# A change to a kernel

A Trainium2 kernel in raw Bass. Each change is traced through the code before it is run; then its result is given, and at the end why.

## The inputs

From the reference program:

~~~python
kernel_name = 'mk_gnn_ffn_d2_gnn_r32_12fd2e'
~~~

The reference program's inputs, by name, type and shape:

~~~text
x: float32 [3125, 256]
src: int32 [50000]
dst: int32 [50000]
L0_gnn_W1: float32 [256, 256]
L0_gnn_b1: float32 [256]
L0_gnn_W2: float32 [256, 256]
L0_gnn_b2: float32 [256]
L0_ffn_W_fx: float32 [256, 512]
L0_ffn_b_fx: float32 [512]
L0_ffn_W_x: float32 [256, 512]
L0_ffn_b_x: float32 [512]
L0_ffn_W_slice: float32 [64, 64]
L0_ffn_b_slice: float32 [64]
L0_ffn_W_q: float32 [64, 64]
L0_ffn_W_k: float32 [64, 64]
L0_ffn_W_v: float32 [64, 64]
L0_ffn_W_out: float32 [512, 256]
L0_ffn_b_out: float32 [256]
L0_ffn_temperature: float32 [1, 8, 1, 1]
L1_gnn_Wq: float32 [256, 256]
L1_gnn_bq: float32 [256]
L1_gnn_Wk: float32 [256, 256]
L1_gnn_bk: float32 [256]
L1_gnn_Wv: float32 [256, 256]
L1_gnn_bv: float32 [256]
L1_gnn_Wp: float32 [256, 256]
L1_gnn_bp: float32 [256]
L1_gnn_ln_g: float32 [256]
L1_gnn_ln_b: float32 [256]
L1_gnn_W1: float32 [1024, 256]
L1_gnn_b1: float32 [1024]
L1_gnn_W2: float32 [256, 1024]
L1_gnn_b2: float32 [256]
L1_ffn_router_w: float32 [32, 256]
L1_ffn_router_b: float32 [32]
L1_ffn_W1: float32 [32, 256, 64]
L1_ffn_b1: float32 [32, 64]
L1_ffn_W2: float32 [32, 64, 256]
L1_ffn_b2: float32 [32, 256]
~~~

## The kernel

This version passes the check below. Parts that the changes do not touch are left out, as marked.

~~~python
from contextlib import ExitStack
import numpy as np
import concourse.bass as bass
from concourse import mybir
F32 = mybir.dt.float32
BF16 = mybir.dt.bfloat16
I32 = mybir.dt.int32
U32 = mybir.dt.uint32
ALU = mybir.AluOpType
ACT = mybir.ActivationFunctionType
AX = mybir.AxisListType.X
P = 128
NODES = 3125
EDGES = 50000
C = 256
KC = C // P
TILES = -(-NODES // P)
ROWS = TILES * P
# ... lines 19 to 26 left out
ADD_LAG = 8
SPREAD_LAG = 2
PAD_DST = ROWS
U = 4
SUMW = C + 1
H0, D0, G0 = 8, 64, 64
INNER = H0 * D0
H1, D1 = 8, 32
ACCW = C + H1
MLP = 4 * C
MC = MLP // P
EXPERTS, HID = 32, C // 4
EC = EXPERTS * HID // P
EPS = 1e-5
def early(t, n):
    return isinstance(t, int) and t < n
def late(t, count, n):
    return isinstance(t, int) and t >= count - n
def pipeline(eng, count, unroll, stages, begin=None):
# ... lines 46 to 54 left out
    last = count // unroll
# ... lines 56 to 62 left out
def landed(t, slot, unroll):
    return (t - slot) * (16 // unroll) + 16
class Chain:
    def __init__(self, eng, sem, start, length):
        self.eng, self.sem, self.start, self.length, self.n = eng, sem, start, length, 0
    def __call__(self, ins):
        ins.then_inc(self.sem, 1)
# ... lines 70 to 72 left out
def chain(eng, sem, length, at=0):
    return lambda t: Chain(eng, sem, length * t + at, length)
WEIGHTS = ["l0_w1t", "l0_w2t", "l0_fx", "l0_slice_out", "l1_qt", "l1_kvt", "l1_pt", "l1_w1t", "l1_w2t",
           "router_t", "moe_w1", "moe_b1", "moe_w2", "moe_b2", "w_slice", "w_q", "w_k", "w_v", "b_fx_row",
           "l1_b1", "ln_g", "ln_b"]
# ... lines 78 to 85 stand in the diff
            return nc.dram_tensor(name, shape, F32, kind="Internal").ap()
        step_src_dram = dram("step_sources", (STEP_TABLE, P))
        kv_dram = dram("kv_rows", (ROWS, 2 * C))
        sums_dram = [dram(f"first_end_sums{u}", (ROWS + P, SUMW)) for u in range(U)]
        wt_dram = dram("slice_weights_t", (TILES, P, INNER))
# ... lines 91 to 97 stand in the diff
            eng.wait_ge(signal, value)
            carry_waits(eng)
        bank = [ctx.enter_context(nc.psum_tensor(f"bank{i}", [P, 512], F32)) for i in range(8)]
        x = sb("x", [P, TILES, C])
        acc = sb("acc", [P, TILES * ACCW])
        q_tab = sb("q_tab", [P, TILES * C])
        ident = sb("ident", [P, P])
        iota_row = sb("iota_row", [P, P])
        ones = sb("ones", [P, P])
# ... lines 107 to 113 left out
        bias = {name: sb("b_" + name, [P, a[name].shape[1]]) for name in BIASES}
        slice_out = sb("slice_out", [P, INNER // P, C])
        b1_mlp = sb("b1_mlp", [P, MC])
        w_logits = sb("w_logits", [P, KC, INNER])
        b_logits = sb("b_logits", [P, INNER])
        moe_mask = sb("moe_mask", [EXPERTS, EXPERTS * HID], BF16)
        countdown = sb("countdown", [P, EXPERTS])
# ... lines 121 to 125 left out
        def normalize_stages(i):
            stats_ready, rstd_ready, pool_chain = norm_sems[i]
            base = norms_before[i]
            norms_before[i] += TILES
            def pool_stage(pool):
                def body(t, u):
                    rs = rstd[:, i, u % 2:u % 2 + 1]
                    fence(pool, stats_ready, base + t + 1)
                    pool.tensor_scalar(rs, mean_var[:, i, u % 2, 1:2], EPS, None, ALU.add).then_inc(pool_chain, 1)
                    pool.wait_ge(pool_chain, base + t + 1)
# ... lines 136 to 142 left out
            def apply(dve, row, out, t, u, out_ready):
                dve.wait_ge(stats_ready, base + t + 1)
                dve.wait_ge(rstd_ready, base + t + 1)
# ... lines 146 to 157 left out
        with ExitStack() as scope:
            def sc(name, shape, dt=F32):
                return scope.enter_context(nc.sbuf_tensor(name, shape, dt))
# ... lines 161 to 165 left out
            tile_end, tile_no = sc("tile_end", [P, TILES - 1]), sc("tile_no", [P, TILES - 1])
# ... lines 167 to 176 left out
            def _(sp):
# ... lines 178 to 181 left out
                for name in BIASES:
                    sp.dma_start(bias[name][:], a[name].broadcast_to((P, a[name].shape[1]))).then_inc(s_w, 16)
# ... lines 184 to 261 left out
        s_xn, s_xt, s_xtc = sem("a_xn_ready"), sem("a_xn_transposed"), sem("a_xnt_copied")
        s_mm, s_added = sem("a_product_ready"), sem("a_added")
        s_nchain, s_addchain = sem("a_norm_chain"), sem("a_add_chain")
        s_kept, s_zeroed = sem("a_xn_kept"), sem("a_mean_tables_zeroed")
        with ExitStack() as scope:
            def sc(name, shape, dt=F32):
                return scope.enter_context(nc.sbuf_tensor(name, shape, dt))
# ... lines 269 to 278 left out
            def _(sp):
                sp.dma_start(w_xt[:], a["w_xt"]).then_inc(s_wx, 16)
                sp.dma_start(b_x[:], a["b_x"]).then_inc(s_wx, 16)
                for table in sums_dram:
                    sp.dma_start(table.rearrange("(t p) w -> p t w", p=P),
                                 q_tab[:, 0:SUMW].unsqueeze(1).broadcast_to((P, TILES + 1, SUMW))).then_inc(s_zeroed, 16)
                sp.wait_ge(s_zeroed, 16 * U)
            @block.gpsimd
            def _(pool):
                pipeline(pool, TILES, 2, [(0, pool_norm(pool))])
# ... lines 289 to 309 left out
                link(dve.tensor_tensor(bias["b1"][:], bias["b1"][:], bias["b2"][:], ALU.add))
                dve.wait_ge(s_fold, 2 * KC + 2)
                def row_of(t):
                    return x[:, bass.ds(t, 1), :].rearrange("p a c -> p (a c)")
# ... lines 314 to 318 left out
                def add(t, u):
                    dve.wait_ge(s_mm, t + 1)
                    row = x[:, bass.ds(t, 1), :].rearrange("p a c -> p (a c)")
                    link = Chain(dve, s_addchain, t, 1)
                    link(dve.tensor_tensor(row, row, bank[6 + u][:, 0:C], ALU.add))
                    dve.tensor_tensor(row, row, bias["b1"][:], ALU.add).then_inc(s_added, 1)
# ... lines 325 to 328 left out
            def _(act):
                def copy(t, u):
                    act.wait_ge(s_xt, t + 1)
                    if not early(t, 2):
                        act.wait_ge(s_mm, t - 1)
                    act.copy(xnt[:, u, :], bank[4 + u][:, 0:C]).then_inc(s_xtc, 1)
                def keep(t, u):
                    act.wait_ge(s_xn, t + 1)
                    act.copy(acc[:, bass.ds(t * ACCW, C)], xn[:, u, :]).then_inc(s_kept, 1)
                pipeline(act, TILES, 2, [(1, keep), (1, copy)])
                act.wait_ge(s_kept, TILES)
# ... lines 340 to 353 left out
                def turn_rows(t, u):
                    pe.wait_ge(s_xn, t + 1)
                    if not early(t, 2):
                        pe.wait_ge(s_xtc, t - 1)
                    for k in range(KC):
                        mm = pe.transpose(bank[4 + u][:, k * P:(k + 1) * P], xn[:, u, k * P:(k + 1) * P], ident[:])
                    mm.then_inc(s_xt, 1)
# ... lines 361 to 370 left out
        G = STEP_UNROLL
# ... lines 372 to 376 left out
        s_add = [sem(f"m_rows_added{u}") for u in range(U)]
        with ExitStack() as scope:
            def sc(name, shape, dt=F32):
                return scope.enter_context(nc.sbuf_tensor(name, shape, dt))
# ... lines 381 to 419 left out
                def add(s, u):
                    if not early(s, U):
                        pool.wait_ge(s_add[u % U], landed(s, u % U, U) - 16)
                    pool.wait_ge(s_target, s + 1)
                    fence(pool, s_total, s + 1)
                    pool.indirect_dma_start(out=sums_dram[u % U], in_=total[:, u % U, :], in_offset=None,
                                            out_offset=bass.IndirectOffsetOnAxis(ap=target[:, u:u + 1], axis=0),
                                            compute_op=ALU.add).then_inc(s_add[u % U], 16)
# ... lines 428 to 486 left out
        s_xn, s_xt, s_xtc = sem("b_xn_ready"), sem("b_xn_transposed"), sem("b_xnt_copied")
        s_log, s_shift, s_exp, s_wgt = sem("b_logits_ready"), sem("b_shifted"), sem("b_exp_ready"), sem("b_weights_ready")
        s_wsum, s_u, s_wt, s_wtc = sem("b_weights_summed"), sem("b_sliced"), sem("b_weights_transposed"), sem("b_wt_copied")
        s_c0, s_c1, s_c2, s_c3 = sem("b_mean_chain"), sem("b_norm_chain"), sem("b_shift_chain"), sem("b_weigh_chain")
        s_init, s_added = sem("b_zeroed"), sem("b_added")
        s_store = [sem(f"b_wt_stored{u}") for u in range(2)]
        s_load = [sem(f"b_sums_landed{u}") for u in range(2)]
        wsum = sb("wsum", [P, INNER])
        with ExitStack() as scope:
            def sc(name, shape, dt=F32):
                return scope.enter_context(nc.sbuf_tensor(name, shape, dt))
# ... lines 498 to 509 left out
                def load(t, u):
                    if not early(t, 2):
                        sp.wait_ge(s_mean, t - 1)
                    for i, table in enumerate(sums_dram):
                        sp.dma_start(sums[:, u % 2, i, :], table.rearrange("(t p) w -> p t w", p=P)[:, bass.ds(t, 1), :]
                                     ).then_inc(s_load[u % 2], 16)
                def store(t, u):
                    sp.wait_ge(s_wtc, t + 1)
                    sp.dma_start(wt_rows[:, bass.ds(t, 1), :], wt[:, u % 2:u % 2 + 1, :]).then_inc(s_store[u % 2], 16)
# ... lines 519 to 546 left out
                def row_of(t):
                    return x[:, bass.ds(t, 1), :].rearrange("p a c -> p (a c)")
# ... lines 549 to 644 left out
            def sc(name, shape, dt=F32):
                return scope.enter_context(nc.sbuf_tensor(name, shape, dt))
# ... lines 647 to 673 left out
                def link(ins):
                    ins.then_inc(s_cv, 1)
                    count[0] += 1
                    dve.wait_ge(s_cv, count[0])
# ... lines 678 to 715 left out
            def _(act):
                act.wait_ge(s_cv, C_SUB)
                act.activation(prob[:], prob[:], ACT.Exp).then_inc(s_ca, 1)
# ... lines 719 to 761 left out
            def _(sp):
                sp.wait_ge(s_cv, C_LAST)
                pairs = attended.rearrange("p (m two) c -> p two m c", two=2)
                for half in range(2):
                    sp.dma_start(slice_out[half * G0:(half + 1) * G0, :, :], pairs[:, half, :, :]).then_inc(s_pack, 16)
                sp.wait_ge(s_pack, 32)
        pool_norm, measure, apply = normalize_stages(0)
        s_o, s_xn, s_xt, s_xtc = sem("d_slices_ready"), sem("d_xn_ready"), sem("d_xn_transposed"), sem("d_xnt_copied")
        s_qkv, s_q, s_kv = sem("d_products_ready"), sem("d_queries_kept"), sem("d_kv_ready")
        s_c1, s_zero, s_added = sem("d_norm_chain"), sem("d_acc_zeroed"), sem("d_added")
        s_load = [sem(f"d_wt_landed{u}") for u in range(2)]
        s_store = [sem(f"d_kv_stored{u}") for u in range(2)]
        with ExitStack() as scope:
            def sc(name, shape, dt=F32):
                return scope.enter_context(nc.sbuf_tensor(name, shape, dt))
# ... lines 777 to 781 left out
            def _(sp):
                def load(t, u):
                    if not early(t, 2):
                        sp.wait_ge(s_o, t - 1)
                    sp.dma_start(wt[:, u:u + 1, :], wt_rows[:, bass.ds(t, 1), :]).then_inc(s_load[u], 16)
                pipeline(sp, TILES, 2, [(0, load)])
            @block.gpsimd
            def _(pool):
                pool.memset(acc[:], 0.0).then_inc(s_zero, 1)
                pipeline(pool, TILES, 2, [(1, pool_norm(pool))])
                pool.wait_ge(s_zero, 1)
            @block.vector
            def _(dve):
                def keep(t, u):
                    dve.wait_ge(s_qkv, t + 1)
                    dve.tensor_tensor(q_tab[:, bass.ds(t * C, C)], bank[4 + u][:, 0:C], bias["bq"][:], ALU.add
                                      ).then_inc(s_q, 1)
                    if not early(t, 2):
                        dve.wait_ge(s_store[u], landed(t, u, 2) - 16)
                    dve.tensor_tensor(kv[:, u, :], bank[6 + u][:], bias["bkv"][:], ALU.add).then_inc(s_kv, 1)
                def row_of(t):
                    return x[:, bass.ds(t, 1), :].rearrange("p a c -> p (a c)")
# ... lines 804 to 823 left out
                def store(t, u):
                    act.wait_ge(s_kv, t + 1)
                    act.dma_start(kv_rows[:, bass.ds(t, 1), :], kv[:, u:u + 1, :]).then_inc(s_store[u], 16)
# ... lines 827 to 858 left out
        s_idx, s_oh, s_oht, s_ohc = sem("e_index_ready"), sem("e_onehot_ready"), sem("e_onehot_transposed"), sem("e_oht_copied")
        s_qe, s_prod, s_clip, s_exp = sem("e_queries_spread"), sem("e_product_ready"), sem("e_scores_clipped"), sem("e_exp_ready")
        s_msg, s_sum, s_acc, s_c = sem("e_message_ready"), sem("e_sum_ready"), sem("e_accumulated"), sem("e_scores_ready")
        Q = SLOTS // 2
        G = STEP_UNROLL
        PAIRS, PG = STEPS_RUN // 2, G // 2
        s_land = [sem(f"e_kv_landed{u}") for u in range(Q)]
        with ExitStack() as scope:
            def sc(name, shape, dt=F32):
                return scope.enter_context(nc.sbuf_tensor(name, shape, dt))
# ... lines 869 to 892 left out
            def _(act):
# ... lines 894 to 898 left out
                def copy_onehot_t(q, u):
# ... lines 900 to 902 left out
                    act.copy(onehot_t[:, u % 2, :], bank[u % 2][:, 0:2 * P]).then_inc(s_ohc, 1)
                def fetch_index(q, u):
                    u %= Q
                    if not early(q, Q):
                        fence(act, s_land[u], pair_landed(q, u) - 32)
                    act.copy(index[:, u, :], src_step[:, bass.ds(2 * q, 2)]).then_inc(s_idx, 1)
                pipeline(act, PAIRS, PG, [(0, fetch_index), (2, exponent), (0, copy_onehot_t)])
            @block.vector
            def _(dve):
                heads = "p i (h d) -> p i h d"
                offsets = [None] * G
                def load_offsets(i, v):
                    if v == 0:
                        offsets[:] = nc.values_load_multi_w_load_instructions(
                            acc_off[0:1, bass.ds(2 * i, G)], engines=(mybir.EngineType.DVE,), min_val=0,
                            max_val=(TILES - 1) * ACCW)[1]
                def make_onehot(q, u):
                    if not early(q, Q):
                        dve.wait_ge(s_sum, 2 * (q - (Q - 1)))
                    dve.tensor_tensor(onehot[:, u % Q, :, :], iota_row[:].unsqueeze(1).broadcast_to((P, 2, P)),
                                      dst_step[:, bass.ds(2 * q, 2)].unsqueeze(2).broadcast_to((P, 2, P)),
                                      ALU.is_equal).then_inc(s_oh, 1)
                def product(q, u):
                    dve.wait_ge(s_qe, q + 1)
                    dve.wait_ge(s_land[u % Q], pair_landed(q, u % Q))
                    if not early(q, 1):
                        dve.wait_ge(s_c, q)
                    dve.scalar_tensor_tensor(out=prod, in0=bank[2 + u % 2][:].rearrange("p (i c) -> p i c", i=2),
                                             scalar=float(D1) ** -0.5, in1=kv[:, u % Q, :, 0:C],
                                             op0=ALU.mult, op1=ALU.mult).then_inc(s_prod, 1)
                def scores(q, u):
                    dve.wait_ge(s_prod, q + 1)
                    dve.tensor_reduce(score[:, u % 2, :, :], prod.rearrange(heads, h=H1), AX, ALU.add).then_inc(s_c, 1)
# ... lines 936 to 945 left out
                def accumulate(q, u):
                    for i in range(2):
# ... lines 948 to 950 left out
                        row = acc[:, bass.ds(offsets[(2 * u + i + ADD_LAG) % G], ACCW)]
                        dve.tensor_tensor(row, row, bank[4 + 2 * (u % 2) + i][:, 0:ACCW], ALU.add).then_inc(s_acc, 1)
# ... lines 953 to 956 left out
            def _(pe):
                offsets = [None] * G
                def load_offsets(i, v):
                    offsets[2 * v:2 * v + 2] = nc.values_load_multi_w_load_instructions(
                        q_off[0:1, bass.ds(2 * i, 2)], engines=(mybir.EngineType.PE,), min_val=0,
                        max_val=(TILES - 1) * C)[1]
# ... lines 963 to 969 left out
                def spread_queries(q, u):
# ... lines 971 to 973 left out
                    for i in range(2):
                        mm = pe.matmul(bank[2 + u % 2][:, i * C:(i + 1) * C], onehot_t[:, u % 2, i * P:(i + 1) * P],
                                       q_tab[:, bass.ds(offsets[(2 * u + i + SPREAD_LAG) % G], C)], start=True, stop=True)
                    mm.then_inc(s_qe, 1)
                def sum_messages(q, u):
                    pe.wait_ge(s_msg, q + 1)
                    for i in range(2):
                        if not early(q, 2):
                            pe.wait_ge(s_acc, 2 * (q - 2) + i + 1)
                        pe.matmul(bank[4 + 2 * (u % 2) + i][:, 0:ACCW], onehot[:, u % Q, i, :], msg[:, u % 2, i, :],
# ... lines 984 to 989 stand in the diff
        s_wv, s_wvt, s_wvtc, s_y = sem("f_attended_ready"), sem("f_attended_transposed"), sem("f_attended_t_copied"), sem("f_y_ready")
# ... lines 991 to 1002 stand in the diff
            inv_den = sc("f_inv_den", [P, H1])
            wv, wvt, feat = (sc("f_" + n, [P, 2, C]) for n in ("wv", "wvt", "feat"))
            y = sc("f_y", [P, C])
# ... lines 1006 to 1029 stand in the diff
            @block.vector
            def _(dve):
                heads = "p (h d) -> p h d"
                def row_of(t):
                    return x[:, bass.ds(t, 1), :].rearrange("p a c -> p (a c)")
                def attended(t, u):
# ... lines 1036 to 1040 left out
                    dve.tensor_tensor(wv[:, u, :].rearrange(heads, h=H1),
                                      acc[:, bass.ds(t * ACCW, C)].rearrange(heads, h=H1),
                                      inv_den[:].unsqueeze(2).broadcast_to((P, H1, D1)), ALU.mult).then_inc(s_wv, 1)
                    measure1(dve, Chain(dve, s_n0, t, 1), row_of(t), t, u)
                    apply1(dve, row_of(t), feat[:, u, :], t, u, s_feat)
                def y_and_norm(t, u):
# ... lines 1047 to 1056 left out
                def down_and_norm(t, u):
                    dve.wait_ge(s_down, t + 1)
                    link = Chain(dve, s_c3, 2 * t, 2)
                    link(dve.tensor_tensor(row_of(t), row_of(t), bank[3][:, 0:C], ALU.add))
                    link(dve.tensor_tensor(row_of(t), row_of(t), bias["b2m"][:], ALU.add))
# ... lines 1062 to 1112 stand in the diff
                    if not early(t, 2):
                        act.wait_ge(s_down, t - 1)
                    for m in range(MC):
                        ins = act.activation(hidden[:, u, m, :], bank[4 + m // 4][:, (m % 4) * P:(m % 4 + 1) * P], ACT.Gelu,
                                             bias=b1_mlp[:, m:m + 1])
                    ins.then_inc(s_gelu, 1)
                def copy_hnt(t, u):
                    act.wait_ge(s_hnt, t + 1)
                    if not early(t, 2):
                        act.wait_ge(s_hid, t - 1)
                    act.copy(hnt[:, u, :], bank[0][:, 0:C]).then_inc(s_hntc, 1)
                def copy_wvt(t, u):
                    act.wait_ge(s_wvt, t + 1)
# ... lines 1126 to 1175 stand in the diff
                                       start=(m == 0), stop=(m == MC - 1))
                    mm.then_inc(s_down, 1)
                def turn_xn(t, u):
                    pe.wait_ge(s_xn, t + 1)
                    pe.wait_ge(s_hntc, TILES if late(t, TILES, 3) else t + 3)
                    if late(t, TILES, 2):
                        pe.wait_ge(s_xntc, t)
                    turn(t, xn[:, u, :], bank[0][:, 0:C], s_xnt)
                def up(t, u):
# ... lines 1185 to 1192 left out
                    mm.then_inc(s_hid, 1)
                def attention_out(t, u):
                    pe.wait_ge(s_wvtc, TILES if late(t, TILES, 2) else t + 2)
# ... lines 1196 to 1201 left out
                def turn_hn(t, u):
# ... lines 1203 to 1205 left out
                    elif not early(t, 1):
                        pe.wait_ge(s_hntc, t)
                    turn(t, hn[:, u, :], bank[0][:, 0:C], s_hnt)
                def turn_wv(t, u):
                    pe.wait_ge(s_wv, t + 1)
                    if not early(t, 2):
                        pe.wait_ge(s_hn, t - 1)
# ... lines 1213 to 1220 stand in the diff
    import concourse.bacc as bacc
    from concourse.bass_utils import run_bass_kernel_spmd
    g = {k: np.asarray(v) for k, v in inputs.items()}
    def by_channel(m):
        return m.reshape(-1, P, m.shape[1]).transpose(1, 0, 2)
# ... lines 1226 to 1228 left out
    moe_w1 = g["L1_ffn_W1"].transpose(1, 0, 2).reshape(C, EXPERTS * HID)
# ... lines 1230 to 1260 left out
    out = nc.dram_tensor("out_rows", OUT_SHAPE, F32, kind="ExternalOutput").ap()
# ... lines 1262 to 1264 left out
~~~

## The check

Each version is built for the chip and then run in the instruction-level simulator with its race detector on. The run must end, and the outputs must be finite and agree with the reference within bounds. A version can fail by a data race, a semaphore race, a deadlock, NaN or inf, wrong values, a read of memory that it has not written, or a refusal by the build. The simulator fills memory that was never written with NaN and refuses most reads of bytes that still belong to an earlier tile.

## Change 1, to the kernel above

~~~diff
--- before.py
+++ after.py
@@ -78,8 +78,10 @@
 BIASES = ["b1", "b2", "b_slice", "b_out", "bq", "bkv", "bp", "b2m", "router_b", "temperature"]
 def build(nc, a, out):
     with ExitStack() as ctx:
+        held = []
         def sem(name):
-            return ctx.enter_context(nc.semaphore(name))
+            held.append(nc.alloc_semaphore(name=name))
+            return held[-1]
         def sb(name, shape, dt=F32):
             return ctx.enter_context(nc.sbuf_tensor(name, shape, dt))
         def dram(name, shape):
@@ -91,7 +93,7 @@
         kv_rows = kv_dram.rearrange("(t p) c -> p t c", p=P)
         wt_rows = wt_dram.rearrange("t p n -> p t n")
         out_rows = out.rearrange("(t p) c -> p t c", p=P)
-        s_fence = sem("fence")
+        s_fence = ctx.enter_context(nc.semaphore("fence"))
         def carry_waits(eng):
             eng.sem_inc(s_fence, 1)
         def fence(eng, signal, value):
@@ -984,6 +986,8 @@
                                   start=True, stop=True).then_inc(s_sum, 1)
                 pipeline(pe, PAIRS, PG, [(SPREAD_LAG // 2, spread_queries), (3, sum_messages), (0, turn_onehot)],
                          load_offsets)
+        picks_flat = w_logits[:].rearrange("p k n -> p (k n)")[:, 0:EXPERTS * TILES]
+        picks = picks_flat.rearrange("p (e t) -> p e t", e=EXPERTS)
         pool_norm1, measure1, apply1 = normalize_stages(0)
         pool_norm2, measure2, apply2 = normalize_stages(1)
         pool_norm3, measure3, apply3 = normalize_stages(2)
@@ -991,12 +995,9 @@
         s_feat, s_hn, s_hnt, s_hntc = sem("f_features_ready"), sem("f_hn_ready"), sem("f_hn_transposed"), sem("f_hnt_copied")
         s_hid, s_gelu, s_down = sem("f_hidden_ready"), sem("f_gelu_ready"), sem("f_down_ready")
         s_xn, s_xnt, s_xntc = sem("g_xn_ready"), sem("g_xn_transposed"), sem("g_xnt_copied")
-        s_route, s_pick, s_pickt, s_picktc = sem("g_router_ready"), sem("g_pick_ready"), sem("g_pick_transposed"), sem("g_pick_t_copied")
-        s_eh, s_relu, s_eo = sem("g_expert_hidden_ready"), sem("g_relu_ready"), sem("g_expert_out_ready")
-        s_done, s_pre = sem("g_rows_done"), sem("g_constants_ready")
-        s_c0, s_c1, s_c3, s_c4, s_c6 = sem("f_attended_chain"), sem("f_y_chain"), sem("f_down_chain"), sem("g_route_chain"), sem("g_out_chain")
+        s_route, s_pick, s_kept, s_pre = sem("g_router_ready"), sem("g_pick_ready"), sem("g_xn_kept"), sem("g_constants_ready")
+        s_c0, s_c1, s_c3, s_c4 = sem("f_attended_chain"), sem("f_y_chain"), sem("f_down_chain"), sem("g_route_chain")
         s_n0, s_n1, s_n3 = sem("f_feature_norm_chain"), sem("f_hn_chain"), sem("g_xn_chain")
-        s_store = [sem(f"g_rows_stored{u}") for u in range(2)]
         with ExitStack() as scope:
             def sc(name, shape, dt=F32):
                 return scope.enter_context(nc.sbuf_tensor(name, shape, dt))
@@ -1006,24 +1007,10 @@
             hn, hnt = sc("f_hn", [P, 2, C]), sc("f_hnt", [P, 2, C])
             units = q_tab[:].rearrange("p (m n) -> p m n", n=P)
             hidden = units[:, 0:2 * MC, :].rearrange("p (u m) n -> p u m n", u=2)
-            e_hidden = units[:, 2 * MC:2 * (MC + EC), :].rearrange("p (u m) n -> p u m n", u=2)
             xn, xnt = sc("g_xn", [P, 2, C]), sc("g_xnt", [P, 2, C])
             logit, is_max, rank, best = (sc("g_" + n, [P, k]) for n, k in (("logit", EXPERTS), ("is_max", EXPERTS),
                                                                           ("rank", EXPERTS), ("best", 1)))
-            pick = sc("g_pick", [P, 2, EXPERTS])
-            pick_t, pick_tb = sc("g_pick_t", [EXPERTS, 2, P]), sc("g_pick_tb", [EXPERTS, 2, P], BF16)
-            res = sc("g_res", [P, 2, C])
             block = scope.enter_context(nc.Block())
-            QC = 4
-            EQ = EC // QC
-            @block.sync
-            def _(sp):
-                def store(t, u):
-                    sp.wait_ge(s_done, t + 1)
-                    sp.dma_start(out_rows[:, bass.ds(t, 1), :], res[:, u:u + 1, :]).then_inc(s_store[u], 16)
-                pipeline(sp, TILES, 2, [(0, store)])
-                for u in range(2):
-                    sp.wait_ge(s_store[u], 16 * len(range(u, TILES, 2)))
             @block.gpsimd
             def _(pool):
                 pipeline(pool, TILES, 2, [(5, pool_norm3(pool)), (2, pool_norm2(pool)), (0, pool_norm1(pool))])
@@ -1062,51 +1049,32 @@
                     measure3(dve, Chain(dve, s_n3, t, 1), row_of(t), t, u)
                     if not early(t, 2):
                         dve.wait_ge(s_xnt, t - 1)
+                        dve.wait_ge(s_kept, t - 1)
                     apply3(dve, row_of(t), xn[:, u, :], t, u, s_xn)
                 def route(t, u):
                     dve.wait_ge(s_route, t + 1)
-                    if not early(t, 2):
-                        dve.wait_ge(s_pickt, t - 1)
                     link = Chain(dve, s_c4, 5 * t, 5)
                     link(dve.tensor_tensor(logit[:], bank[1][:, C:C + EXPERTS], bias["router_b"][:], ALU.add))
                     link(dve.tensor_reduce(best[:], logit[:], AX, ALU.max))
                     link(dve.tensor_scalar(is_max[:], logit[:], best[:], None, ALU.is_equal))
                     link(dve.tensor_tensor(rank[:], is_max[:], countdown[:], ALU.mult))
                     link(dve.tensor_reduce(best[:], rank[:], AX, ALU.max))
-                    dve.tensor_scalar(pick[:, u, :], countdown[:], best[:], None, ALU.is_equal).then_inc(s_pick, 1)
-                def finish(t, u):
-                    dve.wait_ge(s_eo, t + 1)
-                    if not early(t, 2):
-                        dve.wait_ge(s_store[u], landed(t, u, 2) - 16)
-                    dve.scalar_tensor_tensor(out=res[:, u, :], in0=bank[3][:, 0:C], scalar=0.0, in1=row_of(t),
-                                             op0=ALU.max, op1=ALU.add).then_inc(s_done, 1)
+                    dve.tensor_scalar(picks[:, :, bass.ds(t, 1)], countdown[:].unsqueeze(2), best[:], None, ALU.is_equal
+                                      ).then_inc(s_pick, 1)
                 dve.tensor_scalar(countdown[:], iota_row[:, 0:EXPERTS], -1.0, float(EXPERTS), ALU.mult, ALU.add
                                   ).then_inc(s_pre, 1)
                 dve.wait_ge(s_pre, 1)
-                pipeline(dve, TILES, 2, [(9, finish), (7, route), (5, down_and_norm), (2, y_and_norm), (0, attended)])
-                dve.wait_ge(s_done, TILES)
+                pipeline(dve, TILES, 2, [(7, route), (5, down_and_norm), (2, y_and_norm), (0, attended)])
+                dve.wait_ge(s_pick, TILES)
             @block.scalar
             def _(act):
-                def relu(t, u):
-                    for q in range(EQ):
-                        act.wait_ge(s_eh, t * EQ + q + 1)
-                        if q == 0 and not early(t, 2):
-                            act.wait_ge(s_eo, t - 1)
-                        for i in range(QC):
-                            m = q * QC + i
-                            ins = act.activation(e_hidden[:, u, m, :], bank[6 + q % 2][:, i * P:(i + 1) * P], ACT.Relu,
-                                                 bias=w["moe_b1"][:, m:m + 1])
-                        ins.then_inc(s_relu, 1)
-                def copy_pick_t(t, u):
-                    act.wait_ge(s_pickt, t + 1)
-                    if not early(t, 2):
-                        act.wait_ge(s_eo, t - 1)
-                    act.copy(pick_t[:, u, :], bank[1][0:EXPERTS, C + P:C + 2 * P]).then_inc(s_picktc, 1)
-                    act.copy(pick_tb[:, u, :], bank[1][0:EXPERTS, C + P:C + 2 * P]).then_inc(s_picktc, 1)
+                def keep(t, u):
+                    act.wait_ge(s_xn, t + 1)
+                    act.copy(acc[:, bass.ds(t * ACCW, C)], xn[:, u, :]).then_inc(s_kept, 1)
                 def copy_xnt(t, u):
                     act.wait_ge(s_xnt, t + 1)
                     if not early(t, 2):
-                        act.wait_ge(s_eh, (t - 1) * EQ)
+                        act.wait_ge(s_route, t - 1)
                     act.copy(xnt[:, u, :], bank[0][:, 0:C]).then_inc(s_xntc, 1)
                 def gelu(t, u):
                     act.wait_ge(s_hid, t + 1)
@@ -1126,50 +1094,25 @@
                     if not early(t, 2):
                         act.wait_ge(s_y, t - 1)
                     act.copy(wvt[:, u, :], bank[2][:, 0:C]).then_inc(s_wvtc, 1)
-                pipeline(act, TILES, 2, [(8, copy_pick_t), (8, relu), (1, copy_wvt), (6, copy_xnt), (4, gelu), (3, copy_hnt)])
+                pipeline(act, TILES, 2, [(1, copy_wvt), (4, gelu), (6, copy_xnt), (6, keep), (3, copy_hnt)])
+                act.wait_ge(s_kept, TILES)
             @block.tensor
             def _(pe):
                 def turn(t, rows, target, done):
                     for k in range(KC):
                         mm = pe.transpose(target[:, k * P:(k + 1) * P], rows[:, k * P:(k + 1) * P], ident[:])
                     mm.then_inc(done, 1)
-                def experts_out(t, u):
-                    pe.wait_ge(s_xn, TILES if late(t, TILES, 4) else t + 4)
-                    if late(t, TILES, 3):
-                        pe.wait_ge(s_done, t)
-                    for m in range(EC):
-                        if m % QC == 0:
-                            pe.wait_ge(s_relu, t * EQ + m // QC + 1)
-                        pe.matmul(bank[3][:, 0:C], e_hidden[:, u, m, :], w["moe_w2"][:, m, :], start=(m == 0), stop=False)
-                    pe.matmul(bank[3][:, 0:C], pick_t[:, u, :], w["moe_b2"][:], start=False, stop=True).then_inc(s_eo, 1)
-                def experts_hidden(t, u):
-                    pe.wait_ge(s_picktc, 2 * t + 2)
-                    for m in range(EC):
-                        q = m // QC
-                        if m % QC == 0 and not early(t * EQ + q, 2):
-                            pe.wait_ge(s_relu, t * EQ + q - 1)
-                        cols, target = slice(m * P, (m + 1) * P), bank[6 + q % 2][:, (m % QC) * P:(m % QC + 1) * P]
-                        for k in range(KC):
-                            pe.matmul(target, w["moe_w1"][:, k, cols], xnt[:, u, k * P:(k + 1) * P], start=(k == 0), stop=False)
-                        mm = pe.matmul(target, moe_mask[:, cols], pick_tb[:, u, :], start=False, stop=True)
-                        if m % QC == QC - 1:
-                            mm.then_inc(s_eh, 1)
                 def router(t, u):
                     pe.wait_ge(s_xntc, t + 1)
                     if not early(t, 1):
-                        pe.wait_ge(s_picktc, 2 * t)
+                        pe.wait_ge(s_pick, t)
                     for k in range(KC):
                         mm = pe.matmul(bank[1][:, C:C + EXPERTS], xnt[:, u, k * P:(k + 1) * P], w["router_t"][:, k, :],
                                        start=(k == 0), stop=(k == KC - 1))
                     mm.then_inc(s_route, 1)
-                def turn_pick(t, u):
-                    pe.wait_ge(s_pick, t + 1)
-                    pe.transpose(bank[1][0:EXPERTS, C + P:C + 2 * P], pick[:, u, :], ident[:]).then_inc(s_pickt, 1)
                 def down(t, u):
                     pe.wait_ge(s_gelu, t + 1)
-                    if not early(t, 4):
-                        pe.wait_ge(s_done, t - 3)
-                    elif not early(t, 1):
+                    if not early(t, 1):
                         pe.wait_ge(s_xn, t)
                     for m in range(MC):
                         mm = pe.matmul(bank[3][:, 0:C], hidden[:, u, m, :], w["l1_w2t"][:, m, :],
@@ -1213,8 +1156,288 @@
                     elif t == 1:
                         pe.wait_ge(s_wvtc, 1)
                     turn(t, wv[:, u, :], bank[2][:, 0:C], s_wvt)
-                pipeline(pe, TILES, 2, [(6, turn_xn), (8, turn_pick), (9, experts_out), (8, experts_hidden),
-                                        (7, router), (1, turn_wv), (5, down), (4, up), (3, turn_hn), (2, attention_out)])
+                pipeline(pe, TILES, 2, [(7, router), (1, turn_wv), (5, down), (4, up), (6, turn_xn), (2, attention_out),
+                                        (3, turn_hn)])
+        nc.clear_and_free_semaphores(held)
+        nc.all_engine_barrier()
+        held.clear()
+        s_gc, s_gp, s_gd = sem("h_constants_ready"), sem("h_tensor_steps"), sem("h_vector_chain")
+        EPAIRS = EXPERTS // 2
+        MOE_STEPS = TILES + EPAIRS - 1
+        MOE_RUN = -(-MOE_STEPS // 4) * 4
+        ET = EXPERTS * TILES
+        BANKW = 512
+        ROWW = C + EXPERTS
+        sorted_dram = dram("rows_by_expert", (ROWS, ROWW))
+        out_dram = dram("expert_outputs", (ROWS, C))
+        hs = ExitStack()
+        def hsc(name, shape, dt=F32):
+            return hs.enter_context(nc.sbuf_tensor(name, shape, dt))
+        place = hsc("h_place", [P, TILES], U32)
+        walk = hsc("h_walk", [1, 2 * MOE_RUN], I32)
+        less = slice_out[:].rearrange("p m c -> p (m c)")[:, 0:ET]
+        FULL, REST = ET // P, ET % P
+        with ExitStack() as scope:
+            def sc(name, shape, dt=F32):
+                return scope.enter_context(nc.sbuf_tensor(name, shape, dt))
+            totals = sc("h_totals", [P, FULL + 1])
+            totals_b = sc("h_totals_b", [P, FULL + 1, P])
+            chosen = sc("h_chosen", [P, ET])
+            place_f = sc("h_place_f", [P, TILES])
+            tile_end = sc("h_tile_end", [1, TILES])
+            ends, bound = sc("h_ends", [1, EPAIRS - 1]), sc("h_bound", [1, EPAIRS - 1])
+            beyond = sc("h_beyond", [1, EPAIRS - 1, TILES])
+            passed = sc("h_passed", [1, MOE_RUN, EPAIRS - 1])
+            pair_f = sc("h_pair_f", [1, MOE_RUN])
+            block = scope.enter_context(nc.Block())
+            @block.gpsimd
+            def _(pool):
+                pool.memset(less, 1.0).then_inc(s_gc, 1)
+                pool.wait_ge(s_gc, 1)
+                pool.affine_select(out=less, in_=less, compare_op=ALU.is_gt, fill=0.0, base=0,
+                                   pattern=[[1, ET]], channel_multiplier=-1).then_inc(s_gc, 1)
+            @block.tensor
+            def _(pe):
+                pe.wait_ge(s_gc, 2)
+                for c in range(FULL + 1):
+                    n = P if c < FULL else REST
+                    mm = pe.matmul(bank[2][0:n, c:c + 1], picks_flat[:, c * P:c * P + n], ones[:, 0:1], start=True, stop=True)
+                mm.then_inc(s_gp, 1)
+                pe.wait_ge(s_gd, FULL + 3)
+                for b in range(-(-ET // BANKW)):
+                    first, last = b * BANKW, min(ET, (b + 1) * BANKW)
+                    used = [c for c in range(FULL + 1) if c * P < last]
+                    pe.matmul(bank[b][:, 0:last - first], less[:, 0:P], picks_flat[:, first:last], start=True, stop=False,
+                              skip_group_check=True)
+                    for c in used:
+                        n, lo = (P if c < FULL else REST), max(first, c * P)
+                        mm = pe.matmul(bank[b][:, lo - first:last - first], totals_b[0:n, c, :],
+                                       less[0:n, lo - c * P:last - c * P], start=False, stop=(c == used[-1]),
+                                       skip_group_check=True)
+                mm.then_inc(s_gp, 1)
+            @block.vector
+            def _(dve):
+                count = [0]
+                def link(ins):
+                    ins.then_inc(s_gd, 1)
+                    count[0] += 1
+                    dve.wait_ge(s_gd, count[0])
+                dve.wait_ge(s_gp, 1)
+                link(dve.tensor_copy(totals[:, 0:FULL], bank[2][:, 0:FULL]))
+                link(dve.tensor_copy(totals[0:REST, FULL:FULL + 1], bank[2][0:REST, FULL:FULL + 1]))
+                for c in range(FULL + 1):
+                    n = P if c < FULL else REST
+                    link(dve.tensor_scalar(totals_b[0:n, c, :], ones[0:n, :], totals[0:n, c:c + 1], None, ALU.mult))
+                dve.wait_ge(s_gp, 2)
+                for b in range(-(-ET // BANKW)):
+                    first, last = b * BANKW, min(ET, (b + 1) * BANKW)
+                    link(dve.tensor_tensor(chosen[:, first:last], bank[b][:, 0:last - first], picks_flat[:, first:last], ALU.mult))
+                link(dve.tensor_reduce(place_f[:], chosen[:].rearrange("p (e t) -> p t e", e=EXPERTS), AX, ALU.add))
+                link(dve.tensor_copy(place[:], place_f[:]))
+                for m in range(EPAIRS - 1):
+                    j = 2 * (m + 1) * TILES
+                    link(dve.tensor_copy(ends[:, m:m + 1], bank[j // BANKW][0:1, j % BANKW:j % BANKW + 1]))
+                link(dve.tensor_scalar(tile_end[:], iota_row[0:1, 0:TILES], float(P), float(P), ALU.mult, ALU.add))
+                link(dve.tensor_tensor(beyond[:], ends[:].unsqueeze(2).broadcast_to((1, EPAIRS - 1, TILES)),
+                                       tile_end[:].unsqueeze(1).broadcast_to((1, EPAIRS - 1, TILES)), ALU.is_gt))
+                link(dve.tensor_reduce(bound[:], beyond[:], AX, ALU.add))
+                link(dve.tensor_tensor(bound[:], bound[:], iota_row[0:1, 0:EPAIRS - 1], ALU.add))
+                link(dve.tensor_tensor(passed[:], bound[:].unsqueeze(1).broadcast_to((1, MOE_RUN, EPAIRS - 1)),
+                                       iota_row[0:1, 0:MOE_RUN].unsqueeze(2).broadcast_to((1, MOE_RUN, EPAIRS - 1)), ALU.is_lt))
+                link(dve.tensor_reduce(pair_f[:], passed[:], AX, ALU.add))
+                steps = walk[:].rearrange("p (s two) -> p s two", two=2)
+                link(dve.tensor_copy(steps[:, :, 0:1], pair_f[:].unsqueeze(2)))
+                link(dve.tensor_tensor(steps[:, :, 1:2], iota_row[0:1, 0:MOE_RUN].unsqueeze(2), pair_f[:].unsqueeze(2),
+                                       ALU.subtract))
+        s_idx, s_row = sem("i_place_ready"), sem("i_row_ready")
+        s_scat = [sem(f"i_rows_scattered{u}") for u in range(4)]
+        with ExitStack() as scope:
+            def sc(name, shape, dt=F32):
+                return scope.enter_context(nc.sbuf_tensor(name, shape, dt))
+            index, row = sc("i_index", [P, 4], U32), sc("i_row", [P, 4, ROWW])
+            block = scope.enter_context(nc.Block())
+            @block.scalar
+            def _(act):
+                def assemble(t, u):
+                    if not early(t, 4):
+                        act.wait_ge(s_scat[u], landed(t, u, 4) - 16)
+                    act.copy(row[:, u, 0:C], acc[:, bass.ds(t * ACCW, C)]).then_inc(s_row, 1)
+                    act.copy(row[:, u, C:ROWW].unsqueeze(2), picks[:, :, bass.ds(t, 1)]).then_inc(s_row, 1)
+                    act.copy(index[:, u:u + 1], place[:, bass.ds(t, 1)]).then_inc(s_row, 1)
+                pipeline(act, TILES, 4, [(0, assemble)])
+            @block.gpsimd
+            def _(pool):
+                def scatter(t, u):
+                    fence(pool, s_row, 3 * t + 3)
+                    pool.indirect_dma_start(out=sorted_dram, in_=row[:, u, :], in_offset=None,
+                                            out_offset=bass.IndirectOffsetOnAxis(ap=index[:, u:u + 1], axis=0)
+                                            ).then_inc(s_scat[u], 16)
+                pipeline(pool, TILES, 4, [(0, scatter)])
+                for u in range(4):
+                    pool.wait_ge(s_scat[u], 16 * len(range(u, TILES, 4)))
+        s_t, s_tc, s_ptc, s_b, s_bc = (sem("j_transposed"), sem("j_rows_t_copied"), sem("j_pick_t_copied"), sem("j_b2_ready"),
+                                       sem("j_b2_kept"))
+        s_load = [sem(f"j_rows_landed{u}") for u in range(4)]
+        rows_t, total = q_tab, acc
+        picks_t = hsc("h_picks_t", [EXPERTS, TILES * P], BF16)
+        with ExitStack() as scope:
+            def sc(name, shape, dt=F32):
+                return scope.enter_context(nc.sbuf_tensor(name, shape, dt))
+            row, pick_t = sc("j_row", [P, 4, ROWW]), sc("j_pick_t", [EXPERTS, 2, P])
+            block = scope.enter_context(nc.Block())
+            @block.sync
+            def _(sp):
+                ordered = sorted_dram.rearrange("(t p) c -> p t c", p=P)
+                def load(t, u):
+                    if not early(t, 4):
+                        sp.wait_ge(s_t, t - 3)
+                    sp.dma_start(row[:, u:u + 1, :], ordered[:, bass.ds(t, 1), :]).then_inc(s_load[u], 16)
+                pipeline(sp, TILES, 4, [(0, load)])
+            @block.tensor
+            def _(pe):
+                def turn_rows(t, u):
+                    pe.wait_ge(s_load[u], landed(t, u, 4))
+                    if not early(t, 2):
+                        pe.wait_ge(s_tc, t - 1)
+                        pe.wait_ge(s_ptc, 2 * (t - 1))
+                    for k in range(KC):
+                        pe.transpose(bank[u % 2][:, k * P:(k + 1) * P], row[:, u, k * P:(k + 1) * P], ident[:])
+                    pe.transpose(bank[u % 2][0:EXPERTS, C:C + P], row[:, u, C:ROWW], ident[:]).then_inc(s_t, 1)
+                def offset(t, u):
+                    pe.wait_ge(s_ptc, 2 * t + 2)
+                    if not early(t, 2):
+                        pe.wait_ge(s_bc, t - 1)
+                    pe.matmul(bank[2 + u % 2][:, 0:C], pick_t[:, u % 2, :], w["moe_b2"][:], start=True, stop=True
+                              ).then_inc(s_b, 1)
+                pipeline(pe, TILES, 4, [(0, turn_rows), (1, offset)])
+            @block.scalar
+            def _(act):
+                def copy_t(t, u):
+                    act.wait_ge(s_t, t + 1)
+                    act.copy(rows_t[:, bass.ds(t * C, C)], bank[u % 2][:, 0:C]).then_inc(s_tc, 1)
+                    if not early(t, 2):
+                        act.wait_ge(s_b, t - 1)
+                    act.copy(pick_t[:, u % 2, :], bank[u % 2][0:EXPERTS, C:C + P]).then_inc(s_ptc, 1)
+                    act.copy(picks_t[:, bass.ds(t * P, P)], bank[u % 2][0:EXPERTS, C:C + P]).then_inc(s_ptc, 1)
+                pipeline(act, TILES, 4, [(0, copy_t)])
+                act.wait_ge(s_tc, TILES)
+                act.wait_ge(s_ptc, 2 * TILES)
+            @block.vector
+            def _(dve):
+                def keep(t, u):
+                    dve.wait_ge(s_b, t + 1)
+                    dve.tensor_copy(total[:, bass.ds(t * C, C)], bank[2 + u % 2][:, 0:C]).then_inc(s_bc, 1)
+                pipeline(dve, TILES, 4, [(1, keep)])
+                dve.wait_ge(s_bc, TILES)
+        s_w1, s_hid, s_relu, s_eo, s_add = (sem("k_w1_copied"), sem("k_hidden_ready"), sem("k_relu_ready"), sem("k_out_ready"),
+                                            sem("k_added"))
+        with ExitStack() as scope:
+            def sc(name, shape, dt=F32):
+                return scope.enter_context(nc.sbuf_tensor(name, shape, dt))
+            w1, b1 = sc("k_w1", [P, 4, KC, P]), sc("k_b1", [P, 4])
+            hidden = sc("k_hidden", [P, 2, P])
+            block = scope.enter_context(nc.Block())
+            def pair_of(engine, s):
+                return nc.values_load_multi_w_load_instructions(walk[0:1, bass.ds(2 * s, 1)], engines=(engine,), min_val=0,
+                                                                max_val=EPAIRS - 1)[1][0]
+            def tile_of(engine, s):
+                return nc.values_load_multi_w_load_instructions(walk[0:1, bass.ds(2 * s + 1, 1)], engines=(engine,),
+                                                                min_val=0, max_val=TILES - 1)[1][0]
+            @block.scalar
+            def _(act):
+                def fetch(s, u):
+                    pair = pair_of(mybir.EngineType.Activation, s)
+                    if not early(s, 4):
+                        act.wait_ge(s_relu, s - 3)
+                    for k in range(KC):
+                        act.copy(w1[:, u, k, :], w["moe_w1"][:, k, bass.ds(pair * P, P)]).then_inc(s_w1, 1)
+                    act.copy(b1[:, u:u + 1], w["moe_b1"][:, bass.ds(pair, 1)]).then_inc(s_w1, 1)
+                def relu(s, u):
+                    act.wait_ge(s_hid, s + 1)
+                    act.wait_ge(s_w1, (KC + 1) * (s + 1))
+                    if not early(s, 2):
+                        act.wait_ge(s_eo, s - 1)
+                    act.activation(hidden[:, u % 2, :], bank[u % 2][:, 0:P], ACT.Relu, bias=b1[:, u:u + 1]).then_inc(s_relu, 1)
+                pipeline(act, MOE_RUN, 4, [(1, relu), (0, fetch)])
+            @block.tensor
+            def _(pe):
+                def hide(s, u):
+                    pair, tile = pair_of(mybir.EngineType.PE, s), tile_of(mybir.EngineType.PE, s)
+                    pe.wait_ge(s_w1, (KC + 1) * (s + 1))
+                    if not early(s, 2):
+                        pe.wait_ge(s_relu, s - 1)
+                    for k in range(KC):
+                        pe.matmul(bank[u % 2][:, 0:P], w1[:, u, k, :], rows_t[:, bass.ds(tile * C + k * P, P)],
+                                  start=(k == 0), stop=False)
+                    pe.matmul(bank[u % 2][:, 0:P], moe_mask[:, bass.ds(pair * P, P)], picks_t[:, bass.ds(tile * P, P)],
+                              start=False, stop=True).then_inc(s_hid, 1)
+                def put_out(s, u):
+                    pair = pair_of(mybir.EngineType.PE, s)
+                    pe.wait_ge(s_relu, s + 1)
+                    if not early(s, 2):
+                        pe.wait_ge(s_add, s - 1)
+                    pe.matmul(bank[2 + u % 2][:, 0:C], hidden[:, u % 2, :], moe_w2_flat[:, bass.ds(pair * C, C)],
+                              start=True, stop=True).then_inc(s_eo, 1)
+                moe_w2_flat = w["moe_w2"][:].rearrange("p m c -> p (m c)")
+                pipeline(pe, MOE_RUN, 4, [(2, put_out), (1, hide)])
+            @block.vector
+            def _(dve):
+                def add(s, u):
+                    tile = tile_of(mybir.EngineType.DVE, s)
+                    dve.wait_ge(s_eo, s + 1)
+                    if not early(s, 1):
+                        dve.wait_ge(s_add, s)
+                    row = total[:, bass.ds(tile * C, C)]
+                    dve.tensor_tensor(row, row, bank[2 + u % 2][:, 0:C], ALU.add).then_inc(s_add, 1)
+                pipeline(dve, MOE_RUN, 4, [(2, add)])
+                dve.wait_ge(s_add, MOE_RUN)
+        s_out, s_idx, s_done = sem("l_outputs_stored"), sem("l_place_ready"), sem("l_rows_done")
+        s_land = [sem(f"l_outputs_landed{u}") for u in range(4)]
+        s_store = [sem(f"l_rows_stored{u}") for u in range(4)]
+        with ExitStack() as scope:
+            def sc(name, shape, dt=F32):
+                return scope.enter_context(nc.sbuf_tensor(name, shape, dt))
+            index, got, res = sc("l_index", [P, 4], U32), sc("l_got", [P, 4, C]), sc("l_res", [P, 4, C])
+            block = scope.enter_context(nc.Block())
+            @block.sync
+            def _(sp):
+                sp.dma_start(out_dram.rearrange("(t p) c -> p t c", p=P),
+                             total[:, 0:TILES * C].rearrange("p (t c) -> p t c", c=C)).then_inc(s_out, 16)
+                def store(t, u):
+                    sp.wait_ge(s_done, t + 1)
+                    sp.dma_start(out_rows[:, bass.ds(t, 1), :], res[:, u:u + 1, :]).then_inc(s_store[u], 16)
+                pipeline(sp, TILES, 4, [(0, store)])
+                for u in range(4):
+                    sp.wait_ge(s_store[u], 16 * len(range(u, TILES, 4)))
+            @block.scalar
+            def _(act):
+                def fetch_index(t, u):
+                    if not early(t, 4):
+                        fence(act, s_land[u], landed(t, u, 4) - 16)
+                    act.copy(index[:, u:u + 1], place[:, bass.ds(t, 1)]).then_inc(s_idx, 1)
+                pipeline(act, TILES, 4, [(0, fetch_index)])
+            @block.gpsimd
+            def _(pool):
+                pool.wait_ge(s_out, 16)
+                def gather(t, u):
+                    if not early(t, 4):
+                        pool.wait_ge(s_done, t - 3)
+                    fence(pool, s_idx, t + 1)
+                    pool.indirect_dma_start(out=got[:, u, :], out_offset=None, in_=out_dram,
+                                            in_offset=bass.IndirectOffsetOnAxis(ap=index[:, u:u + 1], axis=0)
+                                            ).then_inc(s_land[u], 16)
+                pipeline(pool, TILES, 4, [(0, gather)])
+            @block.vector
+            def _(dve):
+                def finish(t, u):
+                    dve.wait_ge(s_land[u], landed(t, u, 4))
+                    if not early(t, 4):
+                        dve.wait_ge(s_store[u], landed(t, u, 4) - 16)
+                    dve.scalar_tensor_tensor(out=res[:, u, :], in0=got[:, u, :], scalar=0.0,
+                                             in1=x[:, bass.ds(t, 1), :].rearrange("p a c -> p (a c)"),
+                                             op0=ALU.max, op1=ALU.add).then_inc(s_done, 1)
+                pipeline(dve, TILES, 4, [(0, finish)])
+        hs.close()
 OUT_SHAPE = (ROWS, C)
 def kernel(**inputs):
     import ml_dtypes
~~~

### Trace

1. Hunks, in order.
- `sem` now uses `nc.alloc_semaphore` and a `held` list; `s_fence` stays context-owned.
- `picks` aliases `w_logits`.
- The f block loses its sync section, `res`, `pick*`, `e_hidden` and the expert stages. `finish`, `relu`, `copy_pick_t`, `turn_pick` and `experts_*` go.
- `keep` writes `acc`. `route` writes `picks`. The act and PE stage orders change.
- Then come clear, free and barrier, followed by blocks h (ranks and walk), i (scatter), j (load, transpose, b2), k (expert pairs) and l (gather, output).

2. Sizes. TILES = 25, ROWS = 3200, ET = 800, FULL = 6, REST = 32, EC = EPAIRS = 16, MOE_STEPS = MOE_RUN = 40. `w_logits` has 1024 columns per partition and `slice_out` 1024, both at least 800. `acc` has 25·264 = 6600, at least 6400; `q_tab` has 6400.

3. Semaphore clearing. Could an increment still be in flight at `clear_and_free_semaphores`? In f the last values are all consumed: `s_route` 25 by route(24), `s_xntc` 25 by router(24), and `dve.wait_ge(s_pick, TILES)` and `act.wait_ge(s_kept, TILES)` cover the rest. `s_fence`, whose increments nobody visibly waits for, is kept out of `held`. A barrier follows the clear. Final waits of earlier blocks are partly left out.

4. f block, bank 1. Router(t) waits `s_pick >= t`, so route(t-1) has read its logits. The old half for pick transposes is gone. Attention output appears to share bank 2 with `turn_wv`, judging by `s_wvtc, t + 2` and `s_hn, t - 1`; its own target line is left out.

5. Bank 3. Down(t) waits `s_xn >= t`, which covers down_and_norm(t-1)'s read. The experts no longer write there, so the removed `s_done` wait guards nothing.

6. Bank 0. turn_xn(i-6) still precedes turn_hn(i-3). It waits `s_hntc >= t+3`, which is copy_hnt(i-4), from iteration i-1. For t = 23 it adds `s_xntc >= 23`. Moving attention_out before turn_hn keeps it after turn_wv(i-1), which waited for hn(i-3).

7. Deadlock in the new order? At PE iteration i, router needs xntc(i-7) and pick(i-8), both from iteration i-1. Down needs gelu(i-5), from i-1. turn_xn needs xn(i-6), from DVE i-1. On act, gelu(i-4) needs up(i-4), which PE issues before turn_xn(i-6); copy_xnt then follows. DVE down_and_norm(i-5) needs kept and xnt of i-7. Every edge points backward or to an earlier place in the same iteration.

8. `keep` overwrites `acc` row t after `s_xn >= t+1`, and attended(t) read it five iterations earlier on DVE. `xn` slot reuse waits for both `s_xnt` and `s_kept` at t-1. `xnt` reuse waits `s_route >= t-1`, so router(t-2) is done.

9. h, counts. Column c of bank 2 gets per-(expert, tile) totals. Each start clears bits, not data, as the Trainium skill's PSUM page says, so earlier columns survive. PE waits `s_gd >= FULL + 3` = 9: two copies plus seven broadcasts. These match.

10. h, ranks. `less[p,j]` = 1 for j > p. The first matmul gives the exclusive rank within a tile over the full width, with start. Bank 0, c = 1 adds into columns 128:512 from `less[:, 0:384]`. Bank 1, c = 6 uses n = 32, lo = 768, `less[0:32, 0:32]`. The widest index is 800 (c = 0, bank 1). All adds land on set bits. Result: a permutation of 0..3199, since each row has exactly one pick through `countdown`.

11. h, walk. `ends[m]` reads column 50(m+1), at most 750, at partition 0, where the rank is 0. `bound` = last tile reached by the rows of pairs 0..m, or 0 if there are none. pair(s) counts bound+m < s. s = 0 gives pair 0, tile 0. s = 39: bound[14]+14 is at most 38, so pair 15, tile 24. For s = 25+k, pairs 0..k have passed, so tile is at most 24. Moving to the next pair keeps the tile, so a straddled tile is visited by both.

12. i. Act fills slot u with three increments and Pool waits 3t+3. Slot reuse at t = 4, u = 0 waits 16; at t = 24 it waits 96, six scatters. It is a plain wait where the l block uses `fence`. Act is a strict FIFO engine per the skill's TensorE page, so the later index copy stays behind the wait. The final waits cover 112, 96, 96, 96. All 3200 DRAM rows are written once.

13. Load(t) waits `s_t >= t-3`, freeing slot t-4. turn_rows(t) waits `s_tc >= t-1` and `s_ptc >= 2(t-1)`, so all readers of its bank are done. copy_t(t) waits `s_b >= t-1` before overwriting `pick_t`. Offset(t) runs one iteration later and the cycle does not close. `total` reuses `acc`, whose last readers were in block i, behind its scatter waits.

14. k. fetch(s) waits relu(s-4); w1 and b1 give three increments, matched by (KC+1)(s+1). hide(s) waits relu(s-2) before bank u%2. put_out(s) waits add(s-2) before bank 2+u%2. relu(s) waits put_out(s-2) before `hidden`. Order check at iteration i: relu(i-1) needs hide(i-1), behind put_out(i-2), which needs relu(i-2) from i-1. No cycle. The 40 increments match `MOE_RUN`.

15. k, values. Mask plus W1 product plus b1 through Relu leaves only the picked expert's half, and other pairs add zero. `total` already holds b2. Each (pair, tile) is visited once. Is a register offset legal on the stationary `moe_mask`? It is a plain dim-1 offset of a bf16 operand. The skill does not say otherwise, though W1 is copied out first, so this operand stays the least proven.

16. l. Pool waits `s_out >= 16` before any gather. `got` reuse waits `s_done >= t-3` and index reuse fences on `s_land`. finish waits landed(t,u,4), and `res` reuse waits for the store. `max(0) + x` equals the removed `finish`. Sync waits for all stores.

17. Early and late literals depend on the left-out `pipeline` body. The longest lags, 7 on PE with early(t,1) and 6 on act with early(t,2), need static trips through i = 7; the lag-1 uses in the passing code suggest one peeled group beyond the lag.

18. Space. Block l adds 4096+4096+6400+436 bytes, about 15 KB, against about 19 KB in the old f scope. Growth is negative.

19. Weighing. No fault was found. The riskiest accesses are the dynamic `moe_mask` stationary slice and the mass semaphore clear. The clear is closed on its later side by `nc.all_engine_barrier()`. The forecast is a pass, with doubt left for builder rules.

Verdict before the run: it passes the check (chance of passing: 77 in 100).

### Result

The version passed the check.

## Why change 1 passed

A near version failed with a semaphore race:

~~~text
SemaphoreRace: PE (I-10819) waits for semaphore $101 h_constants_ready >= 2 but is not ordered after Pool (I-10809) (cleared it to 0), which can make it false again: on hardware the wait may pass before that, after it, or never.
~~~

From that version to this one:

~~~diff
--- before.py
+++ after.py
@@ -1160,4 +1160,5 @@
                                         (3, turn_hn)])
         nc.clear_and_free_semaphores(held)
+        nc.all_engine_barrier()
         held.clear()
         s_gc, s_gp, s_gd = sem("h_constants_ready"), sem("h_tensor_steps"), sem("h_vector_chain")
~~~

The riskiest place is the recycling of semaphores before the new blocks. `nc.clear_and_free_semaphores(held)` zeroes every semaphore in `held`, which leaves out `s_fence`, and gives the numbers back. The next `sem(...)` calls then take semaphores such as `s_gc`. In the near version `s_gc` was $101, a number that the message says Pool had cleared.

The clear runs on one engine, which the message names as Pool. The engines run independently, so nothing in the call itself holds TensorE back. TensorE's first wait in the next block is `pe.wait_ge(s_gc, 2)`. `nc.all_engine_barrier()` sits between the two, so no engine reaches the new waits until Pool has passed the clear.

The near version lacks exactly that line. Its message says PE (I-10819) waits for `h_constants_ready >= 2` without being ordered after Pool (I-10809), which cleared it to 0. An old count of 2 or more could satisfy the wait before the clear. TensorE could then read `less` before Pool's `memset` and `affine_select` have filled it. Which earlier name held $101, and what value it kept, is not printed.

The deciding rule comes from the message: a wait must be ordered after a clear that can make it false again, unless the wait is finished before the clear, which this new wait is not. Opening a new `nc.Block()` did not supply that order in the near run. The barrier did in this one.

The trace in hindsight. The forecast was right. Step 3 decided it: it saw the clear and "A barrier follows the clear", and step 19 named `nc.all_engine_barrier()` as a closing line. Neither said what the barrier prevents, namely that a new wait such as `pe.wait_ge(s_gc, 2)` could meet an old count on a recycled number. Step 3 asked only about increments still in flight.



Step 4 guessed the bank of attention output, and step 17 guessed how the left-out `pipeline` peels its trips. The pass settles that the build and the simulator accept the dynamic `moe_mask` slice of step 15 and the plain wait before the index copy in step 12. It does not settle either on a chip; not run there.

To carry over. When a change clears and reuses semaphores between blocks, check both sides of the clear: earlier increments and waits must be finished before it, and a barrier or other order must stand between the clear and the first use, wait or increment, of a reused semaphore on every other engine.
